# A change to a kernel

A Trainium2 kernel in raw Bass. Each change is traced through the code before it is run; then its result is given, and at the end why.

## The kernel

This version passes the check below. Parts that the changes do not touch are left out, as marked.

~~~python
from contextlib import ExitStack
import concourse.bass as bass
from concourse import mybir
F32 = mybir.dt.float32
F32R = mybir.dt.float32r
BF16 = mybir.dt.bfloat16
I32 = mybir.dt.int32
ALU = mybir.AluOpType
ACT = mybir.ActivationFunctionType
AX = mybir.AxisListType
P = 128
D = 512
KT = D // P
HEADS = 16
HD = D // HEADS
B = 2
SQ = 1024
CH = 512
RT = CH // P
UNITS = B * HEADS
SCALE = float(HD) ** -0.5
EPS = 1e-5
NEG = -1.0e9
LOWEST = -3.0e38
def ds(start, size):
    return bass.ds(start, size)
class Core:
    def __init__(self, nc, stack, tag):
        self.nc, self.stack, self.tag = nc, stack, tag
        self.sems = []
        stack.callback(self.clear)
    def clear(self):
        self.nc.clear_and_free_semaphores(self.sems)
        self.nc.all_engine_barrier()
    def sbuf(self, name, shape, dtype=F32):
        return self.stack.enter_context(self.nc.sbuf_tensor(f"{self.tag}_{name}", shape, dtype))
    def psum(self, name, shape, dtype=F32):
        return self.stack.enter_context(self.nc.psum_tensor(f"{self.tag}_{name}", shape, dtype))
    def sem(self, name):
        self.sems.append(self.nc.alloc_semaphore(f"{self.tag}_{name}"))
        return self.sems[-1]
def row_bias(vector, parts=P):
    return vector.rearrange("(o f) -> o f", o=1).broadcast_to([parts, vector.shape[0]])
def make_identities(nc, const):
    s_memset = nc.alloc_semaphore("id_memset")
    s_identity = nc.alloc_semaphore("id_identity")
    with nc.Block() as block:
        @block.gpsimd
        def _(pool):
            nc.gpsimd.memset(const["ident"][:], 1.0).then_inc(s_memset, 1)
            nc.gpsimd.memset(const["ones"][:], 1.0).then_inc(s_memset, 1)
            pool.wait_ge(s_memset, 1)
            nc.gpsimd.affine_select(out=const["ident"][:], in_=const["ident"][:], compare_op=ALU.is_equal,
                                    fill=0.0, base=0, pattern=[[-1, P]], channel_multiplier=1).then_inc(s_identity, 1)
        @block.vector
        def _(dve):
            dve.wait_ge(s_identity, 1)
            nc.vector.tensor_copy(const["identb"][:], const["ident"][:]).then_inc(s_identity, 1)
def project(nc, const, tag, src, chunks_per_batch, mats):
    CB = chunks_per_batch
    M = len(mats)
    GROUPS = 4 * M
    T_MATS = [m for m in range(M) if mats[m][0] == "T"]
    V_MATS = [m for m in range(M) if mats[m][0] == "V"]
    with ExitStack() as stack:
# ... lines 66 to 91 left out
        TG = 4 * len(T_MATS)
        block = stack.enter_context(nc.Block())
        @block.sync
        def _(sp):
            for g in range(4):
                sp.sem_inc(t_stored[g], 16)
            for v in range(len(V_MATS)):
                sp.sem_inc(v_stored[v], 16)
            for m, mat in enumerate(mats):
                sp.dma_start(w_stage[:, m], mat[1].rearrange("(k p) n -> p k n", p=P)).then_inc(w_loaded[m], 16)
                if mat[0] == "T":
                    with nc.allow_non_contiguous_dma(reason="a bias, one element per partition"):
                        sp.dma_start(b_col[:, m, :], mat[2].rearrange("(k p) -> p k", p=P)).then_inc(w_loaded[m], 16)
                else:
                    sp.dma_start(b_row[:, m, :], row_bias(mat[2])).then_inc(w_loaded[m], 16)
            def load(c):
                sp.dma_start(x[:, c % 2], src[c * CH:(c + 1) * CH, :].rearrange("(r p) d -> p r d", p=P)).then_inc(
                    x_loaded[c % 2], 16)
            load(0)
            load(1)
            for c in range(B * CB):
                b, j = c // CB, c % CB
                for m, mat in enumerate(mats):
                    if mat[0] == "T":
                        for g in range(4):
                            sp.wait_ge(y_done, c * GROUPS + m * 4 + g + 1 + 4)
                            for to, part in ((mat[3], t_hi), (mat[4], t_lo)):
                                sp.dma_start(to[b * D + g * P:b * D + (g + 1) * P, j * CH:(j + 1) * CH],
                                             part[:, g, :].bitcast(F32)).then_inc(t_stored[g], 16)
                    else:
                        v = V_MATS.index(m)
                        sp.wait_ge(y_done, c * GROUPS + m * 4 + 4 + 4)
# ... lines 124 to 127 left out
            if T_MATS:
                for g in range(4):
                    sp.wait_ge(t_stored[g], 16 + B * CB * len(T_MATS) * 32)
            for v in range(len(V_MATS)):
                sp.wait_ge(v_stored[v], 16 + B * CB * 16)
        @block.tensor
        def _(pe):
            with pe.Fori(0, B) as b:
                for j in range(CB):
                    c = b * CB + j
                    pe.wait_ge(x_loaded[j % 2], b * (CB // 2 * 16) + 16 * (j // 2 + 1))
                    for k in range(KT):
                        pe.wait_ge(x_done, c * KT + k + 1)
                        for r in range(RT):
                            turn = nc.tensor.transpose(ps_x[:, k % 2, r * P:(r + 1) * P],
                                                       x[:, j % 2, r, k * P:(k + 1) * P], const["ident"][:])
                        turn.then_inc(x_turned, 1)
                    pe.wait_ge(x_done, (c + 1) * KT + 2)
                    for m, mat in enumerate(mats):
                        pe.wait_ge(w_done, m + 1)
                        for g in range(4):
# ... lines 149 to 151 left out
                            for k in range(KT):
                                cols = slice(g * P, (g + 1) * P)
                                if mat[0] == "T":
                                    pairs = ((w_hi[:, m, k, cols], xT_hi[:, k, :]), (w_lo[:, m, k, cols], xT_hi[:, k, :]),
                                             (w_hi[:, m, k, cols], xT_lo[:, k, :]))
                                else:
                                    pairs = ((xT_hi[:, k, cols], w_hi[:, m, k, :]), (xT_hi[:, k, cols], w_lo[:, m, k, :]),
                                             (xT_lo[:, k, cols], w_hi[:, m, k, :]))
                                for i, (stationary, moving) in enumerate(pairs):
                                    mm = nc.tensor.matmul(out, stationary, moving, start=(k == 0 and i == 0),
                                                          stop=(k == KT - 1 and i == 2))
                            mm.then_inc(y_ready, 1)
        @block.scalar
        def _(act):
            for m in range(M):
                act.wait_ge(w_loaded[m], 32)
                nc.scalar.activation(w_hi[:, m], w_stage[:, m], ACT.Copy).then_inc(w_split, 1)
            with act.Fori(0, B) as b:
                for j in range(CB):
                    c = b * CB + j
                    for k in range(KT):
                        act.wait_ge(x_turned, c * KT + k + 1)
                        nc.scalar.activation(xT_hi[:, k, :], ps_x[:, k % 2, :], ACT.Copy).then_inc(x_hi_done, 1)
                    for i, m in enumerate(T_MATS):
                        for g in range(4):
                            act.wait_ge(y_ready, c * GROUPS + m * 4 + g + 1)
                            act.wait_ge(t_stored[g], c * (len(T_MATS) * 32) + (i + 1) * 32 - 16)
                            nc.scalar.activation(t_hi[:, g, :], ps_y[:, g, :], ACT.Identity,
                                                 bias=b_col[:, m, g:g + 1]).then_inc(t_hi_done, 1)
        @block.vector
        def _(dve):
            dve.sem_inc(x_done, 2)
            dve.sem_inc(y_done, 4)
            for m in range(M):
                dve.wait_ge(w_split, m + 1)
                nc.vector.tensor_tensor(w_lo[:, m], w_stage[:, m], w_hi[:, m].bitcast(F32), ALU.subtract).then_inc(w_done, 1)
            with dve.Fori(0, B) as b:
                for j in range(CB):
                    c = b * CB + j
                    for k in range(KT):
                        dve.wait_ge(x_hi_done, c * KT + k + 1)
                        nc.vector.tensor_tensor(xT_lo[:, k, :], ps_x[:, k % 2, :], xT_hi[:, k, :].bitcast(F32),
                                                ALU.subtract).then_inc(x_done, 1)
                    for m, mat in enumerate(mats):
                        for g in range(4):
                            if mat[0] == "T":
                                dve.wait_ge(t_hi_done, c * TG + T_MATS.index(m) * 4 + g + 1)
                                nc.vector.scalar_tensor_tensor(out=t_lo[:, g, :], in0=ps_y[:, g, :], scalar=b_col[:, m, g:g + 1],
                                                               in1=t_hi[:, g, :].bitcast(F32), op0=ALU.add,
                                                               op1=ALU.subtract).then_inc(y_done, 1)
                            else:
                                v = V_MATS.index(m)
                                dve.wait_ge(y_ready, c * GROUPS + m * 4 + g + 1)
                                if g == 0:
                                    dve.wait_ge(v_stored[v], 16 * (c + 1))
                                nc.vector.tensor_tensor(v_out[:, v, :, g, :], ps_y[:, g, :].rearrange("p (h d) -> p h d", h=HEADS),
                                                        b_row[:, m, :].rearrange("p (h d) -> p h d", h=HEADS),
                                                        ALU.add).then_inc(y_done, 1)
def attention(nc, const, tag, k_hi, k_lo, q_hi, q_lo, values, outT, sums, mask=None):
    S = k_hi.shape[1]
    KB = S // P
    QB = SQ // P
    HALVES = S // 1024
    NS = QB * HALVES
    SLOTS = 4
    PR = 8
    PAIRS = KB // 2
    PAIR_SLOTS = 4
    BLOCKS = KB // 4
    ROWS = 3 * HD + 3
    LEAD = 4
    AHEAD = [1] * KB
    TURN = NS - LEAD + 1
    assert sum(AHEAD) == NS and NS == KB
    LOADS = 7 * 16
    LAST = UNITS - 1
    LOOPS = UNITS // SLOTS - 1
    uses, step_uses = [], []
    for k in range(KB):
        now = [("tile", n) for n in range(sum(AHEAD[:k]), sum(AHEAD[:k + 1]))] + ([("turn", 0)] if k == TURN else [])
        step_uses.append([(len(uses) + x, use) for x, use in enumerate(now)])
        uses += now
    assert len(uses) == NS + 1 and all(kind == "tile" for kind, _ in uses[-2:])
    PROLOGUE = NS + 1 + LEAD
    with ExitStack() as stack:
        core = Core(nc, stack, tag)
        k_st = core.sbuf("k_st", [P, SLOTS, S], F32R)
        q_st = core.sbuf("q_st", [P, SLOTS, SQ], F32R)
        v_sb = core.sbuf("v_sb", [P, SLOTS, KB, HD])
        prob = core.sbuf("prob", [P, PR, SQ])
        pair = core.sbuf("pair", [P, PAIR_SLOTS, SQ])
        mx = core.sbuf("mx", [P, 2, NS])
        top = core.sbuf("top", [P, QB])
        rest = core.sbuf("rest", [P, 2, QB])
        parts = core.sbuf("parts", [P, QB, 3], BF16)
        o_odd = core.sbuf("o_odd", [P, CH])
        d_odd = core.sbuf("d_odd", [P, CH])
        o_sb = core.sbuf("o_sb", [P, 2, CH])
        d_sb = core.sbuf("d_sb", [P, 2, CH])
        if mask:
            neg = core.sbuf("neg", [P, QB, S], BF16)
            negT = core.sbuf("negT", [P, KB, SQ], BF16)
            live = core.sbuf("live", [P, SQ])
            junk = core.sbuf("junk", [P, NS, S], BF16)
            pace = core.sbuf("pace", [P, NS])
        ps_s = core.psum("ps_s", [P, 2, 2, CH])
        ps_t = core.psum("ps_t", [P, 2, CH])
        ps_o = core.psum("ps_o", [P, CH])
        ps_d = core.psum("ps_d", [P, CH])
        loaded = [core.sem(f"loaded{s}") for s in range(SLOTS)]
        mask_loaded = core.sem("mask_loaded")
        minus_ones = core.sem("minus_ones")
        q_live = core.sem("q_live")
        s_ready = core.sem("s_ready")
        s_done = core.sem("s_done")
        top_chain = core.sem("top_chain")
        parts_done = core.sem("parts_done")
        row_ready = core.sem("row_ready")
        row_done = core.sem("row_done")
        t_ready = core.sem("t_ready")
        exp_done = core.sem("exp_done")
        pair_done = core.sem("pair_done")
        v_done = core.sem("v_done")
        d_done = core.sem("d_done")
        o_half = core.sem("o_half")
        d_half = core.sem("d_half")
        o_out = core.sem("o_out")
        d_out = core.sem("d_out")
        stored = [core.sem(f"stored{s}") for s in range(2)]
        block = stack.enter_context(nc.Block())
        def stream(i, s, n):
            return i * (SLOTS * NS) + (s * NS + n)
        def exps_before(i, s, k):
            return i * (SLOTS * KB * 2) + (s * KB + k) * 2
        @block.sync
        def _(sp):
            def load(u, row, slot):
                rows = ds(row, HD)
                for part, at in ((k_hi, 0), (k_lo, 1), (k_hi, 2)):
                    sp.dma_start(k_st[at * HD:(at + 1) * HD, slot, :].bitcast(F32), part[rows, :]).then_inc(loaded[slot], 16)
                for part, at in ((q_hi, 0), (q_hi, 1), (q_lo, 2)):
                    sp.dma_start(q_st[at * HD:(at + 1) * HD, slot, :].bitcast(F32), part[rows, :]).then_inc(loaded[slot], 16)
                sp.dma_start(v_sb[:, slot].rearrange("p k d -> p (k d)"),
                             values[ds(u, 1)].rearrange("u p f -> (u p) f")).then_inc(loaded[slot], 16)
            def store(u, row, slot, i, s):
                sp.wait_ge(o_out, i * SLOTS + (s + 1 + 1))
                sp.wait_ge(d_out, i * SLOTS + (s + 1 + 1))
                for half in range(2):
                    queries = slice(half * CH, (half + 1) * CH)
                    sp.dma_start(outT[ds(row, HD), queries], o_sb[half * HD:(half + 1) * HD, slot % 2, :]).then_inc(
                        stored[slot % 2], 16)
                    sp.dma_start(sums[ds(u, 1), queries], d_sb[half * HD:half * HD + 1, slot % 2, :]).then_inc(
                        stored[slot % 2], 16)
            for slot in range(2):
                sp.sem_inc(stored[slot], 64)
            for slot in range(SLOTS):
                load(slot, slot * HD, slot)
                if mask and slot == 0:
                    sp.dma_start(live[:], mask[2]).then_inc(mask_loaded, 16)
                    sp.dma_start(neg[:], mask[0]).then_inc(mask_loaded, 16)
                    sp.dma_start(negT[:], mask[1]).then_inc(mask_loaded, 16)
            with sp.Fori(0, LOOPS) as i:
                for slot in range(SLOTS):
                    u_out, row_out = sp.snap(i * SLOTS + slot), sp.snap((i * SLOTS + slot) * HD)
                    u_in, row_in = sp.snap(i * SLOTS + slot + SLOTS), sp.snap((i * SLOTS + slot + SLOTS) * HD)
                    sp.wait_ge(v_done, i * (SLOTS * PAIRS) + ((slot + 1) * PAIRS + PR // 2))
                    load(u_in, row_in, slot)
                    store(u_out, row_out, slot, i, slot)
            for slot in range(SLOTS):
                u = LOOPS * SLOTS + slot
                store(u, u * HD, slot, LOOPS, slot)
            for slot in range(2):
                sp.wait_ge(stored[slot], 64 + UNITS // 2 * 64)
        @block.gpsimd
        def _(pool):
            def wipe(i, s):
                slot = s % SLOTS
                pool.wait_ge(loaded[slot], (i + s // SLOTS + 1) * LOADS)
                nc.gpsimd.tensor_tensor(q_st[0:3 * HD, slot, :], q_st[0:3 * HD, slot, :].bitcast(F32), live[0:3 * HD, :],
                                        ALU.mult).then_inc(q_live, 1)
            def add_pairs(i, s):
                for p in range(PAIRS):
                    pool.wait_ge(exp_done, exps_before(i, s, 2 * p + 2) + 2)
                    if p % 2 == 0:
                        pool.wait_ge(d_done, i * (SLOTS * BLOCKS) + (s * BLOCKS + p // 2 + 1))
                    nc.gpsimd.tensor_tensor(pair[:, p % PAIR_SLOTS, :], prob[:, 2 * p % PR, :], prob[:, (2 * p + 1) % PR, :],
                                            ALU.add).then_inc(pair_done, 1)
            def unit(i, s):
                if mask and not (isinstance(i, int) and i * SLOTS + s + 2 > LAST):
                    wipe(i, s + 2)
                add_pairs(i, s)
            pool.sem_inc(pair_done, PR // 2)
            if mask:
                pool.wait_ge(mask_loaded, 48)
                wipe(0, 0)
                wipe(0, 1)
            unit(0, 0)
            with pool.Fori(0, LOOPS) as i:
                for s in range(1, SLOTS + 1):
                    unit(i, s)
            for s in range(1, SLOTS):
                unit(LOOPS, s)
        @block.tensor
        def _(pe):
            def first_pass(at, i, s, n):
                slot, qb, half = s % SLOTS, n // HALVES, n % HALVES
                if n == 0:
                    pe.wait_ge(loaded[slot], (i + (s // SLOTS + 1)) * LOADS)
                    if mask:
                        pe.wait_ge(q_live, i * SLOTS + (s + 1))
                for j in range(2):
                    mm = nc.tensor.matmul(ps_s[:, at, j, :], q_st[0:3 * HD, slot, qb * P:(qb + 1) * P],
                                          k_st[0:3 * HD, slot, half * 1024 + j * CH:half * 1024 + (j + 1) * CH],
                                          start=True, stop=True)
                mm.then_inc(s_ready, 1)
            def turn_maxima(at, i, s):
                pe.wait_ge(parts_done, i * SLOTS + (s + 1))
                for q in range(QB):
                    mm = nc.tensor.matmul(ps_s[0:3, at, q // 4, q % 4 * P:(q % 4 + 1) * P], parts[:, q, :],
                                          const["identb"][:], start=True, stop=True)
                mm.then_inc(row_ready, 1)
            def use_tile(i, s, x, use):
                kind, n = use
                ahead = 1 if kind == "turn" else 1 + (LEAD + n) // NS
                if isinstance(i, int) and i * SLOTS + s + ahead > LAST:
                    return
                before, period = (uses[x - 2], s) if x >= 2 else (uses[x - 2], s - 1)
                if before[0] == "turn":
                    pe.wait_ge(row_done, i * SLOTS + (period + 2))
                else:
                    number = stream(i, period + 1, LEAD + before[1] + 1)
                    pe.wait_ge(s_done, min(number, UNITS * NS) if isinstance(i, int) else number)
                at = (PROLOGUE + s * (NS + 1) + x) % 2
                if kind == "turn":
                    turn_maxima(at, i, s + 1)
                else:
                    first_pass(at, i, s + ahead, (LEAD + n) % NS)
            def second_pass(i, s, k):
                slot = s % SLOTS
                if k == 0:
                    pe.wait_ge(row_done, i * SLOTS + (s + 1))
                for j in range(2):
                    pe.wait_ge(exp_done, exps_before(i, s, k) + (j + 1))
                    mm = nc.tensor.matmul(ps_t[:, j, :], k_st[0:ROWS, slot, k * P:(k + 1) * P],
                                          q_st[0:ROWS, slot, j * CH:(j + 1) * CH], start=True, stop=not mask)
                    if mask:
                        mm = nc.tensor.matmul(ps_t[:, j, :], const["identb"][:], negT[:, k, j * CH:(j + 1) * CH],
                                              start=False, stop=True)
                    mm.then_inc(t_ready, 1)
            def four_at_once(out, operands, first, last, done):
                for tile in range(4):
                    left, right = operands[tile // 2]
                    half = tile % 2
                    mm = nc.tensor.matmul(out[tile * HD:(tile + 1) * HD, :], left, right[:, half * CH:(half + 1) * CH],
                                          start=first, stop=last)
                mm.then_inc(done, 1)
            def weigh_values(i, s, p):
                slot = s % SLOTS
                pe.wait_ge(exp_done, exps_before(i, s, 2 * p + 2) + 2)
                if p == 0:
                    pe.wait_ge(o_out, i * SLOTS + (s + 1))
                four_at_once(ps_o, [(v_sb[:, slot, k, :], prob[:, k % PR, :]) for k in (2 * p, 2 * p + 1)],
                             p == 0, p == PAIRS - 1, v_done)
            def sum_up(i, s, m):
                pe.wait_ge(pair_done, i * (SLOTS * PAIRS) + (s * PAIRS + 2 * m + 2 + PR // 2))
                if m == 0:
                    pe.wait_ge(d_out, i * SLOTS + (s + 1))
                four_at_once(ps_d, [(const["ones"][:], pair[:, p % PAIR_SLOTS, :]) for p in (2 * m, 2 * m + 1)],
                             m == 0, m == BLOCKS - 1, d_done)
            def unit(i, s, first=False):
                for k in range(KB):
                    for x, use in step_uses[k]:
                        use_tile(i, s, x, use)
                    second_pass(i, s, k)
                    if k % 2 == 0 and k > 0:
                        weigh_values(i, s, k // 2 - 1)
                    elif k % 4 == 1 and k > 1:
                        sum_up(i, s, k // 4 - 1)
                    elif k == 0 and not first:
                        weigh_values(i, s - 1, PAIRS - 1)
                    elif k == 1 and not first:
                        sum_up(i, s - 1, BLOCKS - 1)
            pe.sem_inc(v_done, PR // 2)
            pe.sem_inc(d_done, PAIR_SLOTS // 2)
            for x in range(PROLOGUE):
                if x == NS:
                    turn_maxima(x % 2, 0, 0)
                else:
                    n = x - (x > NS)
                    if x == NS + 2:
                        pe.wait_ge(row_done, 1)
                    elif x >= 2:
                        pe.wait_ge(s_done, n - 1 if x != NS + 1 else NS)
                    first_pass(x % 2, 0, n // NS, n % NS)
            pe.wait_ge(minus_ones, SLOTS)
            if mask:
                pe.wait_ge(mask_loaded, 48)
            unit(0, 0, first=True)
            with pe.Fori(0, LOOPS) as i:
                for s in range(1, SLOTS + 1):
                    unit(i, s)
            for s in range(1, SLOTS):
                unit(LOOPS, s)
            weigh_values(LOOPS, SLOTS - 1, PAIRS - 1)
            sum_up(LOOPS, SLOTS - 1, BLOCKS - 1)
        @block.scalar
        def _(act):
            def exps(i, s, k):
                if k % 2 == 0:
                    act.wait_ge(v_done, i * (SLOTS * PAIRS) + (s * PAIRS + k // 2 + 1))
                    act.wait_ge(pair_done, i * (SLOTS * PAIRS) + (s * PAIRS + k // 2 + 1))
                for j in range(2):
                    act.wait_ge(t_ready, exps_before(i, s, k) + (j + 1))
                    nc.scalar.activation(prob[:, k % PR, j * CH:(j + 1) * CH], ps_t[:, j, :], ACT.Exp,
                                         scale=SCALE).then_inc(exp_done, 1)
            def maxima(at, i, s):
                act.wait_ge(row_ready, i * SLOTS + (s + 1))
                nc.scalar.activation(q_st[3 * HD:ROWS, s % SLOTS, :], ps_s[0:3, at].rearrange("p a b -> p (a b)"),
                                     ACT.Copy).then_inc(row_done, 1)
            def odd_values(i, s):
                act.wait_ge(v_done, i * (SLOTS * PAIRS) + ((s + 1) * PAIRS + PR // 2))
                act.wait_ge(o_out, i * SLOTS + (s + 1))
                nc.scalar.activation(o_odd[0:2 * HD, :], ps_o[2 * HD:4 * HD, :], ACT.Copy).then_inc(o_half, 1)
            def odd_sums(i, s):
                act.wait_ge(d_done, i * (SLOTS * BLOCKS) + ((s + 1) * BLOCKS + PAIR_SLOTS // 2))
                act.wait_ge(d_out, i * SLOTS + (s + 1))
                nc.scalar.activation(d_odd[0:2 * HD, :], ps_d[2 * HD:4 * HD, :], ACT.Copy).then_inc(d_half, 1)
            def unit(i, s, first=False):
                for k in range(KB):
                    exps(i, s, k)
                    if k == 1 and not first:
                        odd_values(i, s - 1)
                    if k == 2 and not first:
                        odd_sums(i, s - 1)
                    if k == TURN and not (isinstance(i, int) and i * SLOTS + s + 1 > LAST):
                        at = (PROLOGUE + s * (NS + 1) + uses.index(("turn", 0))) % 2
                        maxima(at, i, s + 1)
            act.sem_inc(exp_done, 2)
            maxima(NS % 2, 0, 0)
            unit(0, 0, first=True)
            with act.Fori(0, LOOPS) as i:
                for s in range(1, SLOTS + 1):
                    unit(i, s)
            for s in range(1, SLOTS):
                unit(LOOPS, s)
            odd_values(LOOPS, SLOTS - 1)
            odd_sums(LOOPS, SLOTS - 1)
        @block.vector
        def _(dve):
            CHAIN = 5
            def tile_max(at, i, s, n):
                dve.wait_ge(s_ready, stream(i, s, n + 1))
                tile = ps_s[:, at].rearrange("p a b -> p (a b)")
                to = mx[:, s % 2, n:n + 1]
                if mask:
                    nc.vector.memset(pace[:, n:n + 1], 0.0)
                    nc.vector.tensor_tensor_reduce(out=junk[:, n, :], in0=tile, in1=neg[:, n, :], scale=1.0, scalar=LOWEST,
                                                   op0=ALU.add, op1=ALU.max, accum_out=to).then_inc(s_done, 1)
                else:
                    nc.vector.reduce_max(to, tile, AX.X).then_inc(s_done, 1)
            def split_maxima(i, s):
                at = i * (SLOTS * CHAIN) + s * CHAIN
                dve.wait_ge(s_done, stream(i, s, NS))
                halves = mx[:, s % 2].rearrange("p (q h) -> p q h", h=HALVES)
                nc.vector.tensor_tensor(top[:], halves[:, :, 0], halves[:, :, HALVES - 1], ALU.max).then_inc(top_chain, 1)
                dve.wait_ge(top_chain, at + 1)
                nc.vector.tensor_copy(parts[:, :, 0], top[:]).then_inc(top_chain, 1)
                dve.wait_ge(top_chain, at + 2)
                nc.vector.tensor_tensor(rest[:, 0], top[:], parts[:, :, 0], ALU.subtract).then_inc(top_chain, 1)
                dve.wait_ge(top_chain, at + 3)
                nc.vector.tensor_copy(parts[:, :, 1], rest[:, 0]).then_inc(top_chain, 1)
                dve.wait_ge(top_chain, at + 4)
                nc.vector.tensor_tensor(rest[:, 1], rest[:, 0], parts[:, :, 1], ALU.subtract).then_inc(top_chain, 1)
                dve.wait_ge(top_chain, at + 5)
                nc.vector.tensor_copy(parts[:, :, 2], rest[:, 1]).then_inc(parts_done, 1)
            def outputs(i, s):
                slot = s % 2
                dve.wait_ge(o_half, i * SLOTS + (s + 1))
                dve.wait_ge(stored[slot], i * (SLOTS // 2 * 64) + (s // 2 * 64 + 64))
                nc.vector.tensor_tensor(o_sb[0:2 * HD, slot, :], ps_o[0:2 * HD, :], o_odd[0:2 * HD, :], ALU.add).then_inc(o_out, 1)
            def outputs_sums(i, s):
                dve.wait_ge(d_half, i * SLOTS + (s + 1))
                nc.vector.tensor_tensor(d_sb[0:2 * HD, s % 2, :], ps_d[0:2 * HD, :], d_odd[0:2 * HD, :], ALU.add).then_inc(d_out, 1)
            def use_tile(i, s, x, use):
                kind, n = use
                ahead = 1 if kind == "turn" else 1 + (LEAD + n) // NS
                if kind == "turn" or (isinstance(i, int) and i * SLOTS + s + ahead > LAST):
                    return
                tile_max((PROLOGUE + s * (NS + 1) + x) % 2, i, s + ahead, (LEAD + n) % NS)
                if (LEAD + n) % NS == NS - 1:
                    split_maxima(i, s + ahead)
            def unit(i, s, first=False):
                for k in range(KB):
                    for x, use in step_uses[k]:
                        use_tile(i, s, x, use)
                    if k == 1 and not first:
                        outputs(i, s - 1)
                    if k == 3 and not first:
                        outputs_sums(i, s - 1)
            dve.sem_inc(o_out, 1)
            dve.sem_inc(d_out, 1)
            for slot in range(SLOTS):
                nc.vector.memset(k_st[3 * HD:ROWS, slot, :].bitcast(F32), -1.0).then_inc(minus_ones, 1)
            if mask:
                dve.wait_ge(mask_loaded, 48)
            for x in range(PROLOGUE):
                n = x - (x > NS)
                if x != NS:
                    tile_max(x % 2, 0, n // NS, n % NS)
                    if n == NS - 1:
                        split_maxima(0, 0)
            unit(0, 0, first=True)
            with dve.Fori(0, LOOPS) as i:
                for s in range(1, SLOTS + 1):
                    unit(i, s)
            for s in range(1, SLOTS):
                unit(LOOPS, s)
            outputs(LOOPS, SLOTS - 1)
            outputs_sums(LOOPS, SLOTS - 1)
class RowNorm:
    def __init__(self, nc, core, gain, shift, rows_ready, per_chunk, credit):
        self.nc, self.gain, self.shift = nc, gain, shift
        self.rows_ready, self.per_chunk, self.credit = rows_ready, per_chunk, credit
        self.g_row = core.sbuf("g_row", [P, D])
        self.s_row = core.sbuf("s_row", [P, D])
        self.stats = core.sbuf("stats", [P, RT, 6])
        self.mv = core.sbuf("mv", [P, RT, 2])
        self.eps = core.sbuf("eps", [P, 1])
        self.pace = core.sbuf("pace", [P, 8])
        self.std = core.sbuf("std", [P, RT])
        self.rstd = core.sbuf("rstd", [P, RT])
        self.loaded = core.sem("norm_loaded")
        self.eps_set = core.sem("norm_eps_set")
        self.stats_done = core.sem("norm_stats")
        self.var_done = core.sem("norm_var")
        self.std_done = core.sem("norm_std")
        self.rstd_done = core.sem("norm_rstd")
        self.centred = core.sem("norm_centred")
        self.gained = core.sem("norm_gained")
        self.done = core.sem("norm_done")
    def sync_start(self, sp):
        sp.dma_start(self.g_row[:], row_bias(self.gain)).then_inc(self.loaded, 16)
        sp.dma_start(self.s_row[:], row_bias(self.shift)).then_inc(self.loaded, 16)
    def vector_start(self, dve):
        self.nc.vector.memset(self.eps[:], EPS).then_inc(self.eps_set, 1)
    def scalar_start(self, act):
        act.wait_ge(self.eps_set, 1)
    def vector(self, dve, y, c):
        nc = self.nc
        for r in range(RT):
            dve.wait_ge(self.rows_ready, c * self.per_chunk + self.credit + self.per_chunk - RT + r + 1)
            nc.vector.bn_stats(self.stats[:, r, :], y[:, r, :]).then_inc(self.stats_done, 1)
        dve.wait_ge(self.stats_done, (c + 1) * RT)
        nc.vector.memset(self.pace[:], 0.0)
        for r in range(RT):
            nc.vector.bn_aggr(self.mv[:, r, :], self.stats[:, r, :]).then_inc(self.var_done, 1)
        dve.wait_ge(self.std_done, c + 1)
        nc.vector.reciprocal(self.rstd[:], self.std[:]).then_inc(self.rstd_done, 1)
        dve.wait_ge(self.rstd_done, c + 1)
        for r in range(RT):
            nc.vector.tensor_scalar(y[:, r, :], y[:, r, :], self.mv[:, r, 0:1], self.rstd[:, r:r + 1], ALU.subtract,
                                    ALU.mult).then_inc(self.centred, 1)
    def scalar(self, act, c):
        act.wait_ge(self.var_done, c * RT + RT)
        self.nc.scalar.activation(self.std[:], self.mv[:, :, 1], ACT.Sqrt, bias=self.eps[:, 0:1]).then_inc(self.std_done, 1)
    def pool(self, pool, y, c):
        pool.wait_ge(self.loaded, 32)
        for r in range(RT):
            pool.wait_ge(self.centred, c * RT + r + 1)
            self.nc.gpsimd.tensor_tensor(y[:, r, :], y[:, r, :], self.g_row[:], ALU.mult).then_inc(self.gained, 1)
            pool.wait_ge(self.gained, c * RT + r + 1)
            self.nc.gpsimd.tensor_tensor(y[:, r, :], y[:, r, :], self.s_row[:], ALU.add).then_inc(self.done, 1)
def close_attention(nc, const, tag, oT, sums, over_sums, w, bias, residual, norm, out):
    CB = SQ // CH
    with ExitStack() as stack:
# ... lines 627 to 654 left out
        stored = [core.sem(f"stored{s}") for s in range(2)]
        row_norm = RowNorm(nc, core, *norm, y_done, RT, 8) if norm else None
        block = stack.enter_context(nc.Block())
        @block.sync
        def _(sp):
            flat = [a.rearrange("u (a f) -> (u a) f", a=P // UNITS) for a in (sums, over_sums)]
            sp.dma_start(sums_in[:, 0, :], flat[0]).then_inc(sums_loaded, 16)
            sp.dma_start(w_stage[:], w.rearrange("(k p) n -> p k n", p=P)).then_inc(w_loaded, 16)
# ... lines 663 to 683 left out
        def _(pe):
            with pe.Fori(0, B) as b:
                for j in range(CB):
# ... lines 687 to 689 left out
                    for r in range(RT):
                        pe.wait_ge(y_done, c * RT + r + 1)
                        rows = slice(r * P, (r + 1) * P)
                        for k in range(KT):
                            for i, (stationary, moving) in enumerate(((o_hi[:, j, k, rows], w_hi[:, k, :]),
                                                                      (o_hi[:, j, k, rows], w_lo[:, k, :]),
                                                                      (o_lo[:, j, k, rows], w_hi[:, k, :]))):
                                mm = nc.tensor.matmul(ps_y[:, j * RT + r, :], stationary, moving, start=(k == 0 and i == 0),
                                                      stop=(k == KT - 1 and i == 2))
                        mm.then_inc(y_ready, 1)
        @block.scalar
        def _(act):
            act.wait_ge(w_loaded, 16)
            nc.scalar.activation(w_hi[:], w_stage[:], ACT.Copy).then_inc(w_hi_done, 1)
            if norm:
                row_norm.scalar_start(act)
            with act.Fori(0, B) as b:
                for j in range(CB):
                    act.wait_ge(o_divided, b * CB + j + 1)
                    nc.scalar.activation(o_hi[:, j], o_in[:, j], ACT.Copy).then_inc(o_hi_done, 1)
                for j in range(CB):
                    if norm:
                        row_norm.scalar(act, b * CB + j)
# ... lines 713 to 738 left out
        def _(pool):
            pool.wait_ge(b_loaded, 16)
            with pool.Fori(0, B) as b:
# ... lines 742 to 745 left out
                for j in range(CB):
                    c = b * CB + j
                    if norm:
                        row_norm.pool(pool, y[:, j], c)
                        pool.wait_ge(row_norm.done, (c + 1) * RT)
                    else:
                        pool.wait_ge(y_done, (c + 1) * RT + 8)
                    pool.dma_start(out[ds(pool.snap(c * CH), CH), :].rearrange("(r p) d -> p r d", p=P), y[:, j]).then_inc(stored[j], 16)
            for j in range(CB):
                pool.wait_ge(stored[j], B * 16)
def feed_forward(nc, const, tag, src, w1, b1, w2, b2, function, norm, out):
    CB = SQ // CH
    F = w1.shape[1]
    FT = F // P
    WP = 4
    HR = 3
    with ExitStack() as stack:
# ... lines 763 to 794 left out
        stored = [core.sem(f"stored{s}") for s in range(2)]
        row_norm = RowNorm(nc, core, *norm, y_done, RT, RT) if norm else None
        block = stack.enter_context(nc.Block())
        NP = 2 * WP
        def piece(n):
            if n < WP:
                return w1[n * P:(n + 1) * P, :], w1_hi[:, n, :], w1_lo[:, n, :]
            n -= WP
            per = FT // WP
            return (w2[n * per * P:(n + 1) * per * P, :].rearrange("(k p) d -> p k d", p=P),
                    w2_hi[:, n * per:(n + 1) * per, :].rearrange("p k d -> p (k d)"),
                    w2_lo[:, n * per:(n + 1) * per, :].rearrange("p k d -> p (k d)"))
        def hidden_slot(t):
            return t % HR
        @block.sync
        def _(sp):
# ... lines 811 to 815 left out
            def load_rows(b, j):
                row = (b * CB + j) * CH
                sp.dma_start(y[:, j], src[row:row + CH, :].rearrange("(r p) d -> p r d", p=P)).then_inc(
                    x_loaded[j], 16)
            for j in range(CB):
                load_rows(0, j)
            for n in range(NP):
                if n >= 2:
                    sp.wait_ge(w_done, n - 1)
                at, _, _ = piece(n)
                to = w_stage[:, n % 2, :] if n < WP else w_stage[:, n % 2, :].rearrange("p (k d) -> p k d", d=D)
                sp.dma_start(to, at).then_inc(w_loaded[n % 2], 16)
            for b in range(1, B):
# ... lines 829 to 832 left out
        def _(pe):
            with pe.Fori(0, B) as b:
                for j in range(CB):
                    c = b * CB + j
                    pe.wait_ge(x_loaded[j], (b + 1) * 16)
                    for k in range(KT):
                        pe.wait_ge(x_done, c * KT + k + 1)
                        for r in range(RT):
                            turn = nc.tensor.transpose(ps_x[:, k % 2, r * P:(r + 1) * P], y[:, j, r, k * P:(k + 1) * P],
                                                       const["ident"][:])
                        turn.then_inc(x_turned, 1)
                    pe.wait_ge(x_done, (c + 1) * KT + 2)
                    def hidden(t):
                        pe.wait_ge(w_done, WP)
                        pe.wait_ge(h_act_done, c * (2 * FT) + 2 * t + 1)
                        cols = slice(t * P, (t + 1) * P)
                        for k in range(KT):
                            for i, (stationary, moving) in enumerate(((w1_hi[:, k, cols], xT_hi[:, k, :]),
                                                                      (w1_lo[:, k, cols], xT_hi[:, k, :]),
                                                                      (w1_hi[:, k, cols], xT_lo[:, k, :]))):
                                mm = nc.tensor.matmul(ps_h[:, t % 2, :], stationary, moving, start=(k == 0 and i == 0),
                                                      stop=(k == KT - 1 and i == 2))
                        mm.then_inc(h_ready, 1)
                    def output(t):
                        pe.wait_ge(h_done, c * FT + t + 1 + 2)
                        s = hidden_slot(t)
                        for r in range(RT):
# ... lines 860 to 862 left out
                            rows = slice(r * P, (r + 1) * P)
                            for i, (stationary, moving) in enumerate(((h_hi[:, s, rows], w2_hi[:, t, :]),
                                                                      (h_hi[:, s, rows], w2_lo[:, t, :]),
                                                                      (h_lo[:, s, rows], w2_hi[:, t, :]))):
                                mm = nc.tensor.matmul(ps_y[:, r, :], stationary, moving, start=(t == 0 and i == 0),
                                                      stop=(t == FT - 1 and i == 2))
                        mm.then_inc(h_used, 1)
                    for t in range(FT):
# ... lines 871 to 929 left out
        def _(pool):
            pool.sem_inc(h_used, HR)
            pool.wait_ge(b2_loaded, 16)
            with pool.Fori(0, B) as b:
                for j in range(CB):
# ... lines 935 to 938 left out
                    if norm:
                        row_norm.pool(pool, y[:, j], c)
                        pool.wait_ge(row_norm.done, (c + 1) * RT)
                    else:
                        pool.wait_ge(y_done, (c + 1) * RT + RT)
                    pool.dma_start(out[ds(pool.snap(c * CH), CH), :].rearrange("(r p) d -> p r d", p=P), y[:, j]).then_inc(stored[j], 16)
            for j in range(CB):
                pool.wait_ge(stored[j], B * 16)
def prepare_mask(nc, const, tag, mask, neg_out, negT_out, live_out):
    T = SQ // P
    with ExitStack() as stack:
# ... lines 950 to 972 left out
        def _(sp):
            sp.dma_start(m_in[:], mask.rearrange("(t p) k -> p t k", p=P)).then_inc(loaded, 16)
            sp.wait_ge(neg_done, T)
            sp.dma_start(neg_out, neg[:]).then_inc(stored, 16)
            sp.wait_ge(rows_done, 1)
            sp.dma_start(live_out, live_row[:].rearrange("p t k -> p (t k)")).then_inc(stored, 16)
            sp.wait_ge(negT_done, T + 4)
            sp.dma_start(negT_out, negT[:]).then_inc(stored, 16)
            sp.wait_ge(stored, 48)
# ... lines 982 to 996 left out
        def _(pe):
# ... lines 998 to 1003 left out
            for k in range(T):
                pe.wait_ge(negT_done, k + 1)
                for t in range(T):
                    turn = nc.tensor.transpose(ps_n[:, k % 4, t * P:(t + 1) * P], neg[:, t, k * P:(k + 1) * P],
                                               const["identb"][:])
                turn.then_inc(neg_turned, 1)
        @block.scalar
        def _(act):
            act.sem_inc(negT_done, 4)
            act.wait_ge(rows_ready, 1)
            nc.scalar.activation(live_row[:], ps_l[:], ACT.Copy).then_inc(rows_done, 1)
            for k in range(T):
                act.wait_ge(neg_turned, k + 1)
                nc.scalar.activation(negT[:, k, :], ps_n[:, k % 4, :], ACT.Copy).then_inc(negT_done, 1)
_INS = ["x", "ctx_1024", "mask_1x1xSxS_ik0"] + [f"L0_xattn_{n}" for n in
# ... lines 1019 to 1021 left out
def build_program(nc, ins, out):
# ... lines 1023 to 1028 left out
    SC = ins["ctx_1024"].shape[1]
    def dram(name, shape, dtype=F32):
        return nc.dram_tensor(name, shape, dtype).ap()
    def keys(name, s):
        return dram(f"{name}_hi", (B * D, s)), dram(f"{name}_lo", (B * D, s))
# ... lines 1034 to 1040 left out
    T = SQ // P
    neg, negT = dram("neg", (P, T, SQ), BF16), dram("negT", (P, T, SQ), BF16)
    live = dram("live", (P, SQ))
    with ExitStack() as stack:
        const = {
            "ident": stack.enter_context(nc.sbuf_tensor("ident", [P, P], F32)),
            "identb": stack.enter_context(nc.sbuf_tensor("identb", [P, P], BF16)),
            "ones": stack.enter_context(nc.sbuf_tensor("ones", [P, HD], F32)),
# ... lines 1049 to 1065 left out
def kernel(**inputs):
# ... lines 1067 to 1072 left out
    for name in _INS:
        a = _np.ascontiguousarray(inputs[name])
        arrays[f"in_{name}"] = a
        aps[name] = nc.dram_tensor(f"in_{name}", a.shape, _mybir.dt.from_np(a.dtype), kind="ExternalInput").ap()
    shape = tuple(inputs["x"].shape)
    out = nc.dram_tensor("out_rows", shape, F32, kind="ExternalOutput").ap()
# ... lines 1079 to 1082 left out
~~~

## The check

Each version is built for the chip and then run in the instruction-level simulator with its race detector on. The run must end, and the outputs must be finite and agree with the reference within bounds. A version can fail by a data race, a semaphore race, a deadlock, NaN or inf, wrong values, a read of memory that it has not written, or a refusal by the build. The simulator fills memory that was never written with NaN and refuses most reads of bytes that still belong to an earlier tile.

## Change 1, to the kernel above

~~~diff
--- before.py
+++ after.py
@@ -219,19 +219,24 @@
     PAIR_SLOTS = 4
     BLOCKS = KB // 4
     ROWS = 3 * HD + 3
-    LEAD = 4
-    AHEAD = [1] * KB
-    TURN = NS - LEAD + 1
-    assert sum(AHEAD) == NS and NS == KB
+    LEAD = 5
+    FILL = [["tile", "values"], ["tile", "tile"], ["sums", "tile"], ["values"]]
+    FILL += [["tile", "values"], ["tile", "tile"], ["values", "tile"], ["sums"]] * (BLOCKS - 1)
+    FILL[KB - 4].insert(1, "turn")
+    assert sum(fill.count("tile") for fill in FILL) == NS and NS == KB
     LOADS = 7 * 16
     LAST = UNITS - 1
     LOOPS = UNITS // SLOTS - 1
-    uses, step_uses = [], []
-    for k in range(KB):
-        now = [("tile", n) for n in range(sum(AHEAD[:k]), sum(AHEAD[:k + 1]))] + ([("turn", 0)] if k == TURN else [])
-        step_uses.append([(len(uses) + x, use) for x, use in enumerate(now)])
-        uses += now
-    assert len(uses) == NS + 1 and all(kind == "tile" for kind, _ in uses[-2:])
+    uses, steps, counts = [], [], {"tile": 0, "turn": 0, "values": -1, "sums": -1}
+    for fill in FILL:
+        steps.append([])
+        for kind in fill:
+            n = counts[kind]
+            steps[-1].append((kind, n, len(uses)))
+            counts[kind] += 1
+            if kind in ("tile", "turn"):
+                uses.append((kind, n))
+    assert uses[-2][0] == uses[-1][0] == "tile" and counts["values"] == PAIRS - 1 and counts["sums"] == BLOCKS - 1
     PROLOGUE = NS + 1 + LEAD
     with ExitStack() as stack:
         core = Core(nc, stack, tag)
@@ -370,8 +375,7 @@
                     mm = nc.tensor.matmul(ps_s[0:3, at, q // 4, q % 4 * P:(q % 4 + 1) * P], parts[:, q, :],
                                           const["identb"][:], start=True, stop=True)
                 mm.then_inc(row_ready, 1)
-            def use_tile(i, s, x, use):
-                kind, n = use
+            def use_tile(i, s, kind, n, x):
                 ahead = 1 if kind == "turn" else 1 + (LEAD + n) // NS
                 if isinstance(i, int) and i * SLOTS + s + ahead > LAST:
                     return
@@ -420,17 +424,14 @@
                              m == 0, m == BLOCKS - 1, d_done)
             def unit(i, s, first=False):
                 for k in range(KB):
-                    for x, use in step_uses[k]:
-                        use_tile(i, s, x, use)
                     second_pass(i, s, k)
-                    if k % 2 == 0 and k > 0:
-                        weigh_values(i, s, k // 2 - 1)
-                    elif k % 4 == 1 and k > 1:
-                        sum_up(i, s, k // 4 - 1)
-                    elif k == 0 and not first:
-                        weigh_values(i, s - 1, PAIRS - 1)
-                    elif k == 1 and not first:
-                        sum_up(i, s - 1, BLOCKS - 1)
+                    for kind, n, x in steps[k]:
+                        if kind in ("tile", "turn"):
+                            use_tile(i, s, kind, n, x)
+                        elif kind == "values" and (n >= 0 or not first):
+                            weigh_values(i, *((s, n) if n >= 0 else (s - 1, PAIRS - 1)))
+                        elif kind == "sums" and (n >= 0 or not first):
+                            sum_up(i, *((s, n) if n >= 0 else (s - 1, BLOCKS - 1)))
             pe.sem_inc(v_done, PR // 2)
             pe.sem_inc(d_done, PAIR_SLOTS // 2)
             for x in range(PROLOGUE):
@@ -481,9 +482,9 @@
                     exps(i, s, k)
                     if k == 1 and not first:
                         odd_values(i, s - 1)
-                    if k == 2 and not first:
+                    if k == 3 and not first:
                         odd_sums(i, s - 1)
-                    if k == TURN and not (isinstance(i, int) and i * SLOTS + s + 1 > LAST):
+                    if k == KB - 4 and not (isinstance(i, int) and i * SLOTS + s + 1 > LAST):
                         at = (PROLOGUE + s * (NS + 1) + uses.index(("turn", 0))) % 2
                         maxima(at, i, s + 1)
             act.sem_inc(exp_done, 2)
@@ -532,22 +533,22 @@
             def outputs_sums(i, s):
                 dve.wait_ge(d_half, i * SLOTS + (s + 1))
                 nc.vector.tensor_tensor(d_sb[0:2 * HD, s % 2, :], ps_d[0:2 * HD, :], d_odd[0:2 * HD, :], ALU.add).then_inc(d_out, 1)
-            def use_tile(i, s, x, use):
-                kind, n = use
-                ahead = 1 if kind == "turn" else 1 + (LEAD + n) // NS
-                if kind == "turn" or (isinstance(i, int) and i * SLOTS + s + ahead > LAST):
+            def use_tile(i, s, n, x):
+                ahead = 1 + (LEAD + n) // NS
+                if isinstance(i, int) and i * SLOTS + s + ahead > LAST:
                     return
                 tile_max((PROLOGUE + s * (NS + 1) + x) % 2, i, s + ahead, (LEAD + n) % NS)
                 if (LEAD + n) % NS == NS - 1:
                     split_maxima(i, s + ahead)
             def unit(i, s, first=False):
                 for k in range(KB):
-                    for x, use in step_uses[k]:
-                        use_tile(i, s, x, use)
-                    if k == 1 and not first:
+                    if k == 2 and not first:
                         outputs(i, s - 1)
-                    if k == 3 and not first:
+                    if k == 4 and not first:
                         outputs_sums(i, s - 1)
+                    for kind, n, x in steps[k]:
+                        if kind == "tile":
+                            use_tile(i, s, n, x)
             dve.sem_inc(o_out, 1)
             dve.sem_inc(d_out, 1)
             for slot in range(SLOTS):
~~~

### Trace

1. The hunks, in order.
 - Constants: `LEAD` 4 to 5. `FILL` lists PE work per step and replaces `AHEAD`, `TURN` and `step_uses`. `uses` and `steps` are built from it, and `PROLOGUE` follows `LEAD`.
 - PE `use_tile`: new signature, same waits on `s_done` and `row_done`, banks of `ps_s`.
 - PE `unit`: `second_pass` goes first in each k. The tile, turn, `weigh_values` and `sum_up` calls follow `steps` (`ps_o`, `ps_d`).
 - ACT `unit`: `odd_sums` moves from k 2 to k 3, and `maxima` from `TURN` (5) to `KB - 4`.
 - DVE: `use_tile` loses the turn case. `outputs` moves from k 1 to 2 and `outputs_sums` from 3 to 4, both now ahead of that step's tiles.

2. The table. The name `ctx_1024` gives S = 1024, so KB = 8, NS = 8, HALVES = 1, PAIRS = 4, BLOCKS = 2. `* (BLOCKS - 1)` makes one copy, so the `insert` touches no aliased list.
 - k0 t0, values(-1); k1 t1, t2; k2 sums(-1), t3; k3 values 0; k4 t4, turn, values 1; k5 t5, t6; k6 values 2, t7; k7 sums 0.
 - There are 8 tiles. `counts["values"]` ends at 3 and `counts["sums"]` at 1, so the asserts hold.
 - `uses` has 9 entries; x is 0..4 for t0..t4, 5 for the turn, 6..8 for t5..t7. The last two are tiles.
 No other printed line uses `step_uses`, `AHEAD` or `TURN`.

3. Do prologue and units cover every tile once? `PROLOGUE` = 14. x 0..7 are unit 0's tiles, x 8 its turn, x 9..13 unit 1's tiles 0..4. In unit s, t0..t2 are tiles 5..7 of s+1, and t3..t7 are tiles 0..4 of s+2. DVE uses the same `steps`, so both engines see one stream. Covered.

4. Are the two `ps_s` buffers reused only after their readers?
 - Prologue: x 9 waits `s_done` 8 (reader of x 7). x 10 waits `row_done` 1 (the turn). x 11 waits 9, x 12 waits 10, x 13 waits 11, each the tile two places back.
 - Unit 0, x 0: `uses[-2]` is t6, period -1, number 0+5+6+1 = 12, which is prologue x 12. x 1 gives 13.
 - Middle: x 5 (turn) waits for t3. x 7 follows the turn and waits `row_done` s+2; `maxima(0)` made the first, so this is the turn for s+1. x 8 waits for t5.
 - Four units are 36 uses, an even number, so parity holds across `Fori`. ACT's `uses.index(("turn", 0))` is 5, the same buffer as PE.

5. Does the tail ask for an unreachable count? In unit 30 (i = 7, s = 2), t0..t2 run for unit 31 and t3..t7 are skipped. The turn names t3: 224+24+9 = 257, clamped to 256 by `min(number, UNITS * NS)`. The last tile, t2, makes `s_done` 256 at k1. Unit 31 does no tile. The wait ends.

6. Can `split_maxima` overwrite `parts` before an earlier turn has read it? The split for s+1 follows t2 at k1 of unit s. The turn that read the older `parts` stood at k4 of unit s-1. PE waited on its `row_done` before t6, so the `s_ready` of t2 lies behind it. For unit 1, prologue x 10 waited `row_done` 1. The turn at k4 waits `parts_done`, produced by DVE at k1. Ordered both ways. `mx` alternates by parity, and t3 refills parity s%2 long after `split_maxima(s)`.

7. Does the new order of PE, ACT and DVE form a cycle? One middle unit:
 - PE k0 issues values(-1), which completes `v_done` for s-1.
 - ACT after `exps` 1 runs `odd_values`; PE has issued `second_pass` 1 by then.
 - DVE does t0, t1, t2, the split, then `outputs` at k2, waiting for `o_half`. From DVE, PE at k2 needs only `s_done` of t1, which is earlier on DVE.
 - PE values 0 at k3 waits `o_out` s+1, fed by that `outputs`.
 - ACT `odd_sums` after `exps` 3 needs sums(-1), issued at k2, and `t_ready` of step 3, issued at k3.
 - DVE `outputs_sums` at k4 stands before t4. PE t4 waits for t2, the turn for t3; t5 at k5 is the first to need t4. ACT reaches `odd_sums` without PE k5.
 - ACT `maxima` comes after `exps` 4, whose matmuls precede the turn in k4. PE t6 then waits on it, and `second_pass` 6 needs `exps` 5 after it.
 - PE sums 0 at k7 waits `d_out`, made at DVE k4.
 Each wait points backward.

8. Does `prob` or `pair` reuse stall or race? `exps(6)` of unit s waits `v_done` 4s+4, meaning all four weighings of s-1; the last is at k0. `exps(4)` needs values 2 of s-1, at k6. With the credit `PR // 2`, `pair_done` demands the same pair numbers. Pool's p = 2 in unit s waits `d_done` 2s+2, block 1 of s-1, at PE k2. Its p = 0 needs block 0 of s-1, at k7 of s-1. Sums 0 waits `pair_done` 4s+6, pairs 0 and 1, which need `exps` 0..3 only. No stall.

9. Tile 0 of unit s+2 moves from k4 to k2. Are its operands there? `first_pass` waits `loaded` and, with a mask, `q_live` s+3. The load needs `v_done` of s-2, from PE unit s-1 k0, and the preceding `store` of s-3, whose `d_out` came in DVE unit s-2. Pool wipes s+2 right after `add_pairs(s-1)`, whose matmuls all precede unit s. sums(-1), which needs those pairs, precedes t3 at k2. In unit 0, Pool wipes slot 2 before its pairs. No circular wait.

10. Could an incoming load overwrite a slot in use? The load of u+4 waits for the last weighing of u, at k0 of unit u+1. Every `second_pass` and first pass of u was issued earlier on PE, and the Trainium skill's tensor-engine page says matmuls start and complete in program order. Closed.

11. `ps_o` and `ps_d` across engines: values 0 waits `o_out`, which follows both `odd_values` and `outputs` through `o_half`; sums 0 waits `d_out` likewise. `outputs` still waits `stored` before `outputs_sums` writes the same `d_sb` slot. The Trainium skill's PSUM page makes two engines on one bank and quadrant an error; these waits keep them apart. No allocation grows, and no operand shape changes.

12. Edges: `first` skips the n = -1 entries in unit 0. The closing `weigh_values` and `sum_up` supply unit 31's last pair and block, and ACT and DVE close with the matching four calls. `build_program` is partly left out; the arithmetic rests on S = 1024.

13. Nothing is left open. The riskiest new access is DVE's early overwrite of `parts` at k1, closed by `pe.wait_ge(row_done, i * SLOTS + (period + 2))` ahead of later tiles. The forecast is that the version passes.

Verdict before the run: it passes the check (chance of passing: 91 in 100).

### Result

The version deadlocked.

~~~text
DeadlockException: Deadlock detected!
simulate(): machine quiescent with 54 timeline(s) still parked — deadlock:
  core 0 I-20918: parked on SemWait { wait: SyncWait { sync_type: semaphore, id: 118, ant_name: Some("attn0_v_done"), wait_mode: sem_ge_reg, wait_value: None, wait_reg: Some("SP_tmp_3007") }, receive_overhead_ns: 0 }
  core 0 I-3252: parked on SemWait { wait: SyncWait { sync_type: semaphore, id: 116, ant_name: Some("attn0_exp_done"), wait_mode: sem_ge_imm, wait_value: Some(14), wait_reg: None }, receive_overhead_ns: 8 }
  core 0 I-3634: parked on SemWait { wait: SyncWait { sync_type: semaphore, id: 112, ant_name: Some("attn0_parts_done"), wait_mode: sem_ge_imm, wait_value: Some(2), wait_reg: None }, receive_overhead_ns: 29 }
~~~

## Trying a fix

Three of 54 parked timelines are printed. `parts_done` 2 is PE's wait in `turn_maxima(at, 0, 1)`; `exp_done` 14 is Pool's pair 2, needing `exps(5)`; SP waits on `v_done`. With S = 1024, PE's preceding `s_done` 17 would already imply that split. The message therefore points to S = 2048, likely set in left-out input code: KB = NS = 16, BLOCKS = 4. Then `* (BLOCKS - 1)` repeats references to the same inner lists, and `FILL[KB - 4].insert(1, "turn")` adds a turn at k4, k8 and k12. PE meets the first at k4, but unit 1's split follows t10 at k9. The asserts never count turns. Every step needs its own list; copying while `FILL` is built leaves the intended schedule untouched and gives one turn.

~~~diff
--- before.py
+++ after.py
@@ -222,5 +222,5 @@
     LEAD = 5
     FILL = [["tile", "values"], ["tile", "tile"], ["sums", "tile"], ["values"]]
-    FILL += [["tile", "values"], ["tile", "tile"], ["values", "tile"], ["sums"]] * (BLOCKS - 1)
+    FILL += [list(fill) for fill in [["tile", "values"], ["tile", "tile"], ["values", "tile"], ["sums"]] * (BLOCKS - 1)]
     FILL[KB - 4].insert(1, "turn")
     assert sum(fill.count("tile") for fill in FILL) == NS and NS == KB
~~~

With separate lists, `uses` has 17 entries and the sole turn stands at k12, after t10 and its split at k9, matching ACT's `KB - 4`. Four units make 68 uses, so parity holds. The tail turn asks for 513, clamped to 512, which t10 of unit 30 supplies. `odd_sums`, `outputs` and the pair waits point backward at this size too. The remaining risk is a race hidden by the deadlock, or that S was inferred wrongly; neither looks likely. Chance of passing: 91 in 100.

The patched version passed the check.

The pass confirms that separate lists remove the deadlock; the patched version was not run on a chip. The patch cures the fault and gives up nothing of the change. "Every step needs its own list" is too strong: only the entry edited in place, `FILL[KB - 4]`, needs one. S = 2048 and its setting in left-out input code were guesses. At S = 1024 the patch would change nothing, so the two runs prove an S above 1024, but not that value. The printed code shows no second such list.

## Why change 1 failed

The deciding rule is Python's list repetition, from the code: `*` on a list of lists copies references, so `insert` on one entry edits each entry that shares its inner list. One repeat shares nothing, which is why the fault needs BLOCKS above 2.

Before the change, `if k == TURN` added the turn to a fresh list at one k, and `len(uses) == NS + 1` counted it. A chip would likely hang too (not run): the Trainium skill's page on debugging hangs names unsatisfiable semaphore waits as a cause.

The trace in hindsight. Step 2 failed: "The name `ctx_1024` gives S = 1024" and "`* (BLOCKS - 1)` makes one copy, so the `insert` touches no aliased list." The trace saw the aliasing and dismissed it on an input's name. The code takes `S = k_hi.shape[1]`, and `HALVES = S // 1024` with its indexing shows that S above 1024 was meant to work. Running the table at HALVES = 2 shows three turns.

Step 2 also said that the asserts hold without noting that the change dropped `len(uses) == NS + 1`. At S = 2048 that would have refused 19 uses against 17.

The "`TURN` (5)" of step 1, steps 3 to 9, and the k1 of step 13 carry the wrong sizes: at S = 2048 `TURN` was 13, the split comes at k = 9, not k1, and the prologue is 22, not 14. Step 6's claim that the turn at k4 waits for `parts_done` "produced by DVE at k1" and is "Ordered both ways" is therefore false: that turn stands before the split. Step 7's "Each wait points backward" is false for the turn at k = 4. Step 12 conceded that the arithmetic rested on S = 1024, yet step 13 left nothing open.

To carry over. When a schedule is built by repeating nested lists and then edited in place, check whether the inner lists are shared, and run it at a repeat count above one unless the printed shape rules that out. Note which count assert the change removed.
